# Two chained triangle-multiplication layers as one hand-synchronised kernel: five engine programs over thirteen software-pipelined segments

A Trainium2 kernel in raw Bass, reviewed for correctness before it was run.

## The reference

~~~python
import numpy as np
import jax
import jax.numpy as jnp
def _softmax(x, axis=-1):
    return jax.nn.softmax(x, axis=axis)
def _gelu(x):
    return jax.nn.gelu(x, approximate=True)
def _silu(x):
    return jax.nn.silu(x)
def _sigmoid(x):
    return jax.nn.sigmoid(x)
def _layernorm(x, axis=-1, eps=1e-05):
    m = jnp.mean(x, axis=axis, keepdims=True)
    v = jnp.var(x, axis=axis, keepdims=True)
    return (x - m) / jnp.sqrt(v + eps)
def _scatter_add(tgt, idx, src, axis=0):
    return tgt.at[idx].add(src)
def _segment_sum(src, seg, n):
    return jax.ops.segment_sum(src, seg, n)
kernel_name = 'mk_conv_seq_d2_conv_nhwc128_r2_6e53fd'
def setup_inputs(seed: int=0):
    np.random.seed(seed)
    _w = jnp.asarray
    def _rec_inputs():
        import jax
        import jax.numpy as jnp
        _gk = jax.random.key(seed)
        x = -0.000125 + 0.9999 * jax.random.normal(jax.random.fold_in(_gk, 1), (1, 256, 256, 64), jnp.float32)
        return x
    x = _rec_inputs()
    def _L0_conv_setup():
        import jax, jax.numpy as jnp
        import numpy as np
        C_Z = 64
        C_HID = 64
        def _layer_norm(x, w, b, eps=1e-05):
            mu = jnp.mean(x, axis=-1, keepdims=True)
            var = jnp.mean(jnp.square(x - mu), axis=-1, keepdims=True)
            return (x - mu) * jax.lax.rsqrt(var + eps) * w + b
        key = jax.random.key(seed)
        ks = jax.random.split(key, 8)
        B, N = (1, 256)
        z = jax.random.normal(ks[0], (B, N, N, C_Z), dtype=jnp.float32)
        mask = jnp.ones((B, N, N), dtype=jnp.float32)
        s = 0.02
        params = {'ln_w': jnp.ones((C_Z,), jnp.float32), 'ln_b': jnp.zeros((C_Z,), jnp.float32), 'W_ap': jax.random.normal(ks[1], (C_Z, C_HID), jnp.float32) * s, 'b_ap': jnp.zeros((C_HID,), jnp.float32), 'W_ag': jax.random.normal(ks[2], (C_Z, C_HID), jnp.float32) * s, 'b_ag': jnp.zeros((C_HID,), jnp.float32), 'W_bp': jax.random.normal(ks[3], (C_Z, C_HID), jnp.float32) * s, 'b_bp': jnp.zeros((C_HID,), jnp.float32), 'W_bg': jax.random.normal(ks[4], (C_Z, C_HID), jnp.float32) * s, 'b_bg': jnp.zeros((C_HID,), jnp.float32), 'W_z': jax.random.normal(ks[5], (C_HID, C_Z), jnp.float32) * s, 'b_z': jnp.zeros((C_Z,), jnp.float32)}
        return {'z': z, 'mask': mask, **params}
    _L0_conv_all = _L0_conv_setup()
    _L0_conv_in = {k: v for k, v in _L0_conv_all.items() if k in ('mask', 'ln_w', 'ln_b', 'W_ap', 'b_ap', 'W_ag', 'b_ag', 'W_bp', 'b_bp', 'W_bg', 'b_bg', 'W_z', 'b_z')}
    del _L0_conv_all
    def _L1_conv_setup():
        import jax, jax.numpy as jnp
        import numpy as np
        EPS = 1e-05
        def _layernorm(x, w, b):
            m = jnp.mean(x, axis=-1, keepdims=True)
            v = jnp.mean(jnp.square(x - m), axis=-1, keepdims=True)
            return (x - m) * jax.lax.rsqrt(v + EPS) * w + b
        key = jax.random.key(seed)
        ks = jax.random.split(key, 8)
        N, S, Z, E = (1, 256, 64, 64)
        scale = 0.02
        return {'pair_repr': jax.random.normal(ks[0], (N, S, S, Z), dtype=jnp.float32), 'ln1_w': jnp.ones((Z,), jnp.float32), 'ln1_b': jnp.zeros((Z,), jnp.float32), 'left1': jax.random.normal(ks[1], (Z, E), jnp.float32) * scale, 'left2': jax.random.normal(ks[2], (Z, E), jnp.float32) * scale, 'right1': jax.random.normal(ks[3], (Z, E), jnp.float32) * scale, 'right2': jax.random.normal(ks[4], (Z, E), jnp.float32) * scale, 'ln2_w': jnp.ones((E,), jnp.float32), 'ln2_b': jnp.zeros((E,), jnp.float32), 'out_w': jax.random.normal(ks[5], (E, Z), jnp.float32) * scale, 'gate': jax.random.normal(ks[6], (Z, Z), jnp.float32) * scale}
    _L1_conv_all = _L1_conv_setup()
    _L1_conv_in = {k: v for k, v in _L1_conv_all.items() if k in ('ln1_w', 'ln1_b', 'left1', 'left2', 'right1', 'right2', 'ln2_w', 'ln2_b', 'out_w', 'gate')}
    del _L1_conv_all
    return {'x': x, 'L0_conv_mask': _L0_conv_in['mask'], 'L0_conv_ln_w': _L0_conv_in['ln_w'], 'L0_conv_ln_b': _L0_conv_in['ln_b'], 'L0_conv_W_ap': _L0_conv_in['W_ap'], 'L0_conv_b_ap': _L0_conv_in['b_ap'], 'L0_conv_W_ag': _L0_conv_in['W_ag'], 'L0_conv_b_ag': _L0_conv_in['b_ag'], 'L0_conv_W_bp': _L0_conv_in['W_bp'], 'L0_conv_b_bp': _L0_conv_in['b_bp'], 'L0_conv_W_bg': _L0_conv_in['W_bg'], 'L0_conv_b_bg': _L0_conv_in['b_bg'], 'L0_conv_W_z': _L0_conv_in['W_z'], 'L0_conv_b_z': _L0_conv_in['b_z'], 'L1_conv_ln1_w': _L1_conv_in['ln1_w'], 'L1_conv_ln1_b': _L1_conv_in['ln1_b'], 'L1_conv_left1': _L1_conv_in['left1'], 'L1_conv_left2': _L1_conv_in['left2'], 'L1_conv_right1': _L1_conv_in['right1'], 'L1_conv_right2': _L1_conv_in['right2'], 'L1_conv_ln2_w': _L1_conv_in['ln2_w'], 'L1_conv_ln2_b': _L1_conv_in['ln2_b'], 'L1_conv_out_w': _L1_conv_in['out_w'], 'L1_conv_gate': _L1_conv_in['gate']}
def reference(x, L0_conv_mask, L0_conv_ln_w, L0_conv_ln_b, L0_conv_W_ap, L0_conv_b_ap, L0_conv_W_ag, L0_conv_b_ag, L0_conv_W_bp, L0_conv_b_bp, L0_conv_W_bg, L0_conv_b_bg, L0_conv_W_z, L0_conv_b_z, L1_conv_ln1_w, L1_conv_ln1_b, L1_conv_left1, L1_conv_left2, L1_conv_right1, L1_conv_right2, L1_conv_ln2_w, L1_conv_ln2_b, L1_conv_out_w, L1_conv_gate):
    import jax
    import jax.numpy as jnp
    def _L0_conv_ref(z, mask, ln_w, ln_b, W_ap, b_ap, W_ag, b_ag, W_bp, b_bp, W_bg, b_bg, W_z, b_z):
        import jax, jax.numpy as jnp
        import numpy as np
        C_Z = 64
        C_HID = 64
        def _layer_norm(x, w, b, eps=1e-05):
            mu = jnp.mean(x, axis=-1, keepdims=True)
            var = jnp.mean(jnp.square(x - mu), axis=-1, keepdims=True)
            return (x - mu) * jax.lax.rsqrt(var + eps) * w + b
        z_norm = _layer_norm(z, ln_w, ln_b)
        m = mask[..., None]
        a = (z_norm @ W_ap + b_ap) * jax.nn.sigmoid(z_norm @ W_ag + b_ag) * m
        b = (z_norm @ W_bp + b_bp) * jax.nn.sigmoid(z_norm @ W_bg + b_bg) * m
        out = jnp.einsum('bikc,bkjc->bijc', a, b)
        return z + (out @ W_z + b_z)
    def _L1_conv_ref(pair_repr, ln1_w, ln1_b, left1, left2, right1, right2, ln2_w, ln2_b, out_w, gate):
        import jax, jax.numpy as jnp
        import numpy as np
        EPS = 1e-05
        def _layernorm(x, w, b):
            m = jnp.mean(x, axis=-1, keepdims=True)
            v = jnp.mean(jnp.square(x - m), axis=-1, keepdims=True)
            return (x - m) * jax.lax.rsqrt(v + EPS) * w + b
        residual = pair_repr
        x = _layernorm(pair_repr, ln1_w, ln1_b)
        left = jax.nn.sigmoid(x @ left1) * (x @ left2)
        right = jax.nn.sigmoid(x @ right1) * (x @ right2)
        p = jnp.einsum('nsre,nkre->nske', left, right)
        p = _layernorm(p, ln2_w, ln2_b)
        g = jax.nn.sigmoid(jnp.einsum('nsrz,zy->nsry', x, gate))
        q = jnp.einsum('nrse,ez->nsrz', p, out_w) * g
        return residual + q
    def _gn(v, G=32, eps=1e-05):
        B_, H_, W_, C_ = v.shape
        g = v.reshape(B_, H_, W_, G, C_ // G)
        m = jnp.mean(g, axis=(1, 2, 4), keepdims=True)
        s = jnp.var(g, axis=(1, 2, 4), keepdims=True)
        return ((g - m) / jnp.sqrt(s + eps)).reshape(v.shape)
    def _ln_c(v, eps=1e-06):
        m = jnp.mean(v, axis=-1, keepdims=True)
        s = jnp.var(v, axis=-1, keepdims=True)
        return (v - m) / jnp.sqrt(s + eps)
    def _ln_t(v, eps=1e-05):
        m = jnp.mean(v, axis=-1, keepdims=True)
        s = jnp.var(v, axis=-1, keepdims=True)
        return (v - m) / jnp.sqrt(s + eps)
    def _to_tokens(v):
        B_, H_, W_, C_ = v.shape
        return v.reshape(B_, H_ * W_, C_)
    def _from_tokens(t, like):
        return t.reshape(like.shape)
    x = _L0_conv_ref(x, L0_conv_mask, L0_conv_ln_w, L0_conv_ln_b, L0_conv_W_ap, L0_conv_b_ap, L0_conv_W_ag, L0_conv_b_ag, L0_conv_W_bp, L0_conv_b_bp, L0_conv_W_bg, L0_conv_b_bg, L0_conv_W_z, L0_conv_b_z)
    x = _L1_conv_ref(x, L1_conv_ln1_w, L1_conv_ln1_b, L1_conv_left1, L1_conv_left2, L1_conv_right1, L1_conv_right2, L1_conv_ln2_w, L1_conv_ln2_b, L1_conv_out_w, L1_conv_gate)
    return x
_drawn_inputs = setup_inputs
def setup_inputs(seed=0):
    import zlib
    import numpy as np
    out = dict(_drawn_inputs(seed))
    spreads = {'L0_conv_ln_w': (1.0, 0.6),
     'L0_conv_ln_b': (0.0, 0.313),
     'L0_conv_b_ap': (0.0, 0.1),
     'L0_conv_b_ag': (0.0, 2.0),
     'L0_conv_b_bp': (0.0, 0.1),
     'L0_conv_b_bg': (0.0, 0.8),
     'L0_conv_b_z': (0.0, 0.1),
     'L1_conv_ln1_w': (1.0, 0.6),
     'L1_conv_ln1_b': (0.0, 0.291),
     'L1_conv_ln2_w': (1.0, 0.6),
     'L1_conv_ln2_b': (0.0, 0.8)}
    factors = {'L0_conv_W_ag': 8.0,
     'L0_conv_W_bg': 8.0,
     'L1_conv_left1': 8.0,
     'L1_conv_right1': 8.0,
     'L1_conv_gate': 8.0}
    for name, (base, spread) in spreads.items():
        noise = np.random.default_rng([zlib.crc32(name.encode()), seed]).standard_normal(out[name].shape)
        drawn = base * np.exp(spread * noise) if base else spread * noise
        out[name] = jnp.asarray(drawn.astype(out[name].dtype))
    for name, factor in factors.items():
        out[name] = (out[name] * factor).astype(out[name].dtype)
    return out
~~~

## The kernel

A first version; none has passed the check yet.

The kernel computes both layers in one launch on a 256×256×64 tensor. It normalises columns, turns them into a feature-major bf16 high/low form in DRAM, projects and gates them, contracts per channel, and applies the output projection and residual. Thirteen segments overlap the normalisation of one quadrant with the generation and contraction of another. Each engine walks the same step grid with its own lags, and counting semaphores preloaded with `START` order the engines. Buffers are aliased (`gt` on `split`, `gchunk`/`gspread` on `xt` and `masks`) so that everything fits in SBUF.

~~~python
from contextlib import ExitStack
import concourse.bass as bass
from concourse import mybir
F32 = mybir.dt.float32
BF16 = mybir.dt.bfloat16
ALU = mybir.AluOpType
ACT = mybir.ActivationFunctionType
P = 128
C = 64
N = 256
HALVES = N // P
EPS = 1e-5
COLS = 8
STEPS = P // COLS
GRP = 16
GROUPS = P // GRP
CHUNKS = HALVES * GROUPS
UNROLL = 4
LAG = 4
CG = 8
START = 4
def after(step):
    return START + 1 + step
SEGMENTS = [
    dict(norm=("z", 0, 0), gen=None, contract=False),
    dict(norm=("z", 1, 0), gen=None, contract=False),
    dict(norm=("z", 0, 1), gen=(0, "rhs", "col", 0), contract=False),
    dict(norm=("z", 1, 1), gen=(0, "lhs", "row", 0), contract=True),
    dict(norm=("x", 0, 0), gen=(0, "lhs", "row", 1), contract=True),
    dict(norm=("x", 1, 0), gen=(0, "rhs", "col", 1), contract=True),
    dict(norm=("x", 1, 1), gen=(0, "lhs", "row", 0), contract=True),
    dict(norm=("x", 0, 1), gen=(1, "lhs", "row", 1), contract=False),
    dict(norm=None, gen=(1, "rhs", "row", 1), contract=True),
    dict(norm=("p", 1, 1), gen=(1, "rhs", "row", 0), contract=True),
    dict(norm=("p", 1, 0), gen=(1, "lhs", "row", 0), contract=True),
    dict(norm=("p", 0, 0), gen=(1, "rhs", "row", 1), contract=True),
    dict(norm=("p", 0, 1), gen=None, contract=False),
]
X_BASE = 4 * STEPS
P_BASE = 8 * STEPS
GROUPS_C = C // CG
def number_segments():
    m = k = e = rows = cols = 0
    for seg in SEGMENTS:
        seg.update(m0=m, k0=k, e0=e, rows0=rows, cols0=cols)
        m += STEPS if seg["norm"] else 0
        k += CHUNKS if seg["gen"] else 0
        rows += CHUNKS if seg["gen"] and seg["gen"][2] == "row" else 0
        cols += CHUNKS if seg["gen"] and seg["gen"][2] == "col" else 0
        e += GROUPS_C if seg["contract"] else 0
number_segments()
ROUNDS = STEPS // UNROLL
def walk(eng, seg, body, before_tail=None):
    def looking_back(r, j):
        def at(lag):
            back = j < lag
            r1, j1 = (r - 1, j - lag + UNROLL) if back else (r, j - lag)
            if isinstance(r, int) and not 0 <= r1 < ROUNDS:
                return None
            return r1, j1
        return at
    for j in range(UNROLL):
        body(looking_back(0, j))
    with eng.Fori(1, ROUNDS, 1) as r:
        for j in range(UNROLL):
            body(looking_back(r, j))
    if before_tail:
        before_tail()
    if seg["norm"]:
        for j in range(LAG):
            body(looking_back(ROUNDS, j), tail=True)
def number(r, j):
    return UNROLL * r + j
def triangle_layers(nc, x, mask, ln_w, ln_b, W_ap, b_ap, W_ag, b_ag, W_bp, b_bp, W_bg, b_bg,
                    W_z, b_z, ln1_w, ln1_b, left1, left2, right1, right2, ln2_w, ln2_b, out_w,
                    gate, out):
    x3, out3 = x[0], out[0]
    xt_dram = [nc.dram_tensor(f"xt{n}", [HALVES, P, GROUPS, N, GRP], BF16).ap() for n in range(2)]
    x1_dram = nc.dram_tensor("x1", [N, N, C], F32).ap()
    with ExitStack() as ctx:
        def sb(name, shape, dt=F32):
            return ctx.enter_context(nc.sbuf_tensor(name, shape, dt))
        def sem(name):
            return ctx.enter_context(nc.semaphore(name))
        operand = {"lhs": sb("lhs", [P, HALVES, C, P]), "rhs": sb("rhs", [P, HALVES, C, P])}
        quad = sb("quad", [P, P, C])
        chunk = sb("chunk", [P, 2, P * GRP], BF16)
        sig = sb("sig", [P, 2, COLS, C])
        masks = sb("masks", [P, 2, HALVES, N])
        mask_kj, mask_ki = masks[:, 0], masks[:, 1]
        xin = sb("xin", [P, 4, COLS, C])
        xc = sb("xc", [P, 2, COLS, C])
        split = sb("split", [P, 2, COLS, 2, C], BF16)
        gt = split[:, :, :, :, :].bitcast(F32).rearrange("p b t a c -> p b t (a c)")
        xt = sb("xt", [P, 2, GROUPS, GRP, GRP], BF16)
        gchunk = xt[:, 0].rearrange("p g j r -> p (g j r)")
        gspread = [xt[:, 1].rearrange("p g j r -> p (g j r)"),
                   masks[:, :, :, :].rearrange("p a h n -> p (a h n)").bitcast(BF16)]
        opair = sb("opair", [P, COLS // 2, P])
        stats = sb("stats", [P, 2, COLS, 3])
        rstd = sb("rstd", [P, 2, COLS])
        var = sb("var", [P, 2, COLS])
        ident = sb("ident", [P, P])
        ident_b = sb("ident_b", [P, P], BF16)
        ones_b = sb("ones_b", [P, P], BF16)
        w_lhs = [sb(f"w_lhs{n}", [P, 2, 2 * C], BF16) for n in range(2)]
        w_rhs = [sb(f"w_rhs{n}", [P, 2, 2 * C], BF16) for n in range(2)]
        w_gate = sb("w_gate", [P, 2, C], BF16)
        w_out = [sb(f"w_out{n}", [P, P]) for n in range(2)]
        bz_rows = sb("bz_rows", [P, C], BF16)
        ln2 = sb("ln2", [P, 2])
        eps = sb("eps", [P, 1])
        minus_half = sb("minus_half", [P, COLS])
        banks = [ctx.enter_context(nc.psum_tensor(f"bank{n}", [P, 2, 512], F32)) for n in range(2)]
        ps_t = ctx.enter_context(nc.psum_tensor("ps_t", [P, COLS // 2, P], F32))
        ps_w = ctx.enter_context(nc.psum_tensor("ps_w", [P, COLS, C], F32))
        ps_x = ctx.enter_context(nc.psum_tensor("ps_x", [P, 2, COLS, P], BF16))
        ps_g = ps_x[:, 0].bitcast(F32)
        loaded = sem("loaded")
        zeroed = sem("zeroed")
        idents = sem("idents")
        prep_v, prep_pe = sem("prep_v"), sem("prep_pe")
        ready = sem("ready")
        x_landed = [sem(f"x_landed{n}") for n in range(4)]
        x_stored = [sem(f"x_stored{n}") for n in range(4)]
        chunk_landed = [sem(f"chunk_landed{n}") for n in range(2)]
        cols_landed, gchunk_landed = sem("cols_landed"), sem("gchunk_landed")
        cols_spread, gate_spread = sem("cols_spread"), sem("gate_spread")
        xt_stored = [sem(f"xt_stored{n}") for n in range(2)]
        stats_done, centred, std_done = sem("stats_done"), sem("centred"), sem("std_done")
        var_done, rstd_done = sem("var_done"), sem("rstd_done")
        normed, high_done, low_done = sem("normed"), sem("high_done"), sem("low_done")
        x_turned, xt_done = sem("x_turned"), sem("xt_done")
        projected, gated, masked, made = sem("projected"), sem("gated"), sem("masked"), sem("made")
        contracted, quad_done = sem("contracted"), sem("quad_done")
        paired, turned, turned_out = sem("paired"), sem("turned"), sem("turned_out")
        mixed, added = sem("mixed"), sem("added")
        gate_mm, gate_sig, scaled, summed = (sem("gate_mm"), sem("gate_sig"), sem("scaled"),
                                             sem("summed"))
        scratch = quad[:, :, :].rearrange("p j c -> p (j c)")
        at = [0]
        def temp(rows, width):
            at[0] += width
            return scratch[0:rows, at[0] - width:at[0]]
        sets = [
            (w_lhs[0], W_ag, W_ap, b_ag, b_ap, 0), (w_rhs[0], W_bg, W_bp, b_bg, b_bp, 0),
            (w_lhs[1], right1, right2, None, None, 1), (w_rhs[1], left1, left2, None, None, 1),
            (w_gate, gate, None, None, None, 1),
        ]
        raw = [temp(C, C if s[2] is None else 2 * C) for s in sets]
        scaled_w = [temp(C, C if s[2] is None else 2 * C) for s in sets]
        bias_row = [temp(1, 2 * C) if s[3] is not None else None for s in sets]
        norm_w = [temp(C, 1) for _ in range(2)]
        norm_b = [temp(C, 1) for _ in range(2)]
        fold = temp(C, P)
        put_bias = [temp(C, P) for _ in range(2)]
        bz = temp(P, C)
        bz_rest = [temp(P, C) for _ in range(2)]
        bz_part = [temp(P, C // 2).bitcast(BF16) for _ in range(3)]
        prep_ps = [banks[0][:, 0, 0:2 * C], banks[0][:, 1, 0:2 * C], banks[1][:, 0, 0:2 * C],
                   banks[1][:, 1, 0:2 * C], ps_w[:, 0:2, :].rearrange("p a c -> p (a c)")]
        def column(v):
            return v.rearrange("(c a) -> c a", a=1)
        def row(v):
            return v.rearrange("(a c) -> a c", a=1)
        loads = []
        for n, (dst, wg, wv, bg, bv, layer) in enumerate(sets):
            loads.append((raw[n][:, 0:C], wg))
            if wv is not None:
                loads.append((raw[n][:, C:2 * C], wv))
            if bg is not None:
                loads += [(bias_row[n][:, 0:C], row(bg)), (bias_row[n][:, C:2 * C], row(bv))]
        for n, (w, b) in enumerate([(ln_w, ln_b), (ln1_w, ln1_b)]):
            loads += [(norm_w[n], column(w)), (norm_b[n], column(b))]
        for n, v in enumerate((ln2_w, ln2_b)):
            loads += [(ln2[h * C:(h + 1) * C, n:n + 1], column(v)) for h in range(2)]
        loads.append((bz, row(b_z).broadcast_to([P, C])))
        loads.append((mask_kj[:, :, :], mask[0].rearrange("(h p) j -> p h j", p=P)))
        loads_diag = [(w_out[n][h * C:(h + 1) * C, h * C:(h + 1) * C], w)
                      for n, w in enumerate((W_z, out_w)) for h in range(2)]
        LOADED = 16 * (len(loads) + len(loads_diag))
        block = ctx.enter_context(nc.Block())
        @block.sync
        def _(sp):
            for s in x_stored:
                sp.sem_inc(s, 16)
            for dst, src in loads:
                sp.dma_start(dst, src).then_inc(loaded, 16)
            sp.wait_ge(zeroed, 1)
            for dst, src in loads_diag:
                sp.dma_start(dst, src).then_inc(loaded, 16)
            def load_x(seg, r, j):
                kind, rh, ch = seg["norm"]
                m = seg["m0"] + number(r, j)
                if kind != "p":
                    sp.wait_ge(centred, after(m - 4))
                if kind != "z":
                    sp.wait_ge(x_stored[j], 16 * (r + (seg["m0"] - X_BASE) // 4 + 1))
                src = (x1_dram if kind == "p" else x3)
                sp.dma_start(xin[:, j], src[rh * P:(rh + 1) * P, bass.ds(ch * P + COLS * number(r, j), COLS), :]
                             ).then_inc(x_landed[j], 16)
            def load_chunk(seg, r, j):
                layer, _, kind, half = seg["gen"]
                group, other = 2 * r + j // 2, j % 2
                buf = chunk[:, j % 2 if kind == "row" else 0]
                if kind == "col" and not (isinstance(r, int) and (r, j) == (0, 0)):
                    sp.wait_ge(cols_spread, after(seg["cols0"] + number(r, j) - 1))
                else:
                    sp.wait_ge(projected, after(2 * (seg["k0"] + number(r, j) - 2) + 1))
                if kind == "row":
                    src = xt_dram[layer][half, :, bass.ds(group, 1), other * P:(other + 1) * P, :]
                    dst = buf.rearrange("p (g j r) -> p g j r", g=1, r=GRP)
                else:
                    src = xt_dram[layer][other, :, :, bass.ds(half * P + GRP * group, GRP), :]
                    dst = buf.rearrange("p (g j r) -> p g j r", g=GROUPS, r=GRP)
                sp.dma_start(dst, src).then_inc(chunk_landed[j % 2] if kind == "row" else cols_landed,
                                                16)
            def load_gate(seg, r, j):
                _, rh, ch = seg["norm"]
                sp.wait_ge(gate_spread, after((seg["m0"] - P_BASE) // 2 + 2 * r + j // 2 - 1))
                sp.dma_start(gchunk.rearrange("p (g j r) -> p g j r", g=GROUPS, r=GRP),
                             xt_dram[1][rh, :, :, bass.ds(ch * P + COLS * number(r, j), GRP), :]
                             ).then_inc(gchunk_landed, 16)
            def store_x(seg, r, j):
                kind, rh, ch = seg["norm"]
                m = seg["m0"] + number(r, j)
                if kind == "x":
                    sp.wait_ge(added, after(m - X_BASE))
                    dst = x1_dram
                else:
                    sp.wait_ge(summed, after(m - P_BASE))
                    dst = out3
                sp.dma_start(dst[rh * P:(rh + 1) * P, bass.ds(ch * P + COLS * number(r, j), COLS), :],
                             xin[:, j]).then_inc(x_stored[j], 16)
            def store_xt(seg, r, j):
                kind, rh, ch = seg["norm"]
                sp.wait_ge(xt_done, after(seg["m0"] + number(r, j)))
                sp.dma_start(xt_dram[kind == "x"][rh, :, :, bass.ds(ch * P + COLS * UNROLL * r + COLS * (j - 1), GRP), :],
                             xt[:, j // 2]).then_inc(xt_stored[j // 2], 16)
            def wait_stored(seg):
                pairs = min(seg["m0"], P_BASE) // 4
                if pairs:
                    for n in range(2):
                        sp.wait_ge(xt_stored[n], 16 * pairs)
                if seg["m0"] > X_BASE:
                    for n in range(4):
                        sp.wait_ge(x_stored[n], 16 + 16 * (seg["m0"] - X_BASE) // 4)
            for n, seg in enumerate(SEGMENTS):
                wait_stored(seg)
                if n and SEGMENTS[n - 1]["gen"] and SEGMENTS[n - 1]["gen"][2] == "col":
                    sp.wait_ge(projected, after(2 * seg["k0"] - 1))
                def body(at, tail=False, seg=seg):
                    if seg["gen"] and at(0):
                        load_chunk(seg, *at(0))
                    if not seg["norm"]:
                        return
                    kind = seg["norm"][0]
                    if at(0):
                        load_x(seg, *at(0))
                        if kind == "p" and at(0)[1] % 2 == 0:
                            load_gate(seg, *at(0))
                    if kind == "x" and at(2):
                        store_x(seg, *at(2))
                    if kind == "p" and at(4):
                        store_x(seg, *at(4))
                    if kind != "p" and at(4) and at(4)[1] % 2 == 1:
                        store_xt(seg, *at(4))
                walk(sp, seg, body)
            for n in range(4):
                sp.wait_ge(x_stored[n], 16 + 16 * (3 * 4 * STEPS - X_BASE) // 4)
        @block.gpsimd
        def _(pool):
            g = nc.gpsimd
            for s in (centred, masked, summed, var_done):
                pool.sem_inc(s, START)
            g.memset(ident[:, :], 0.0).then_inc(idents, 1)
            for n in range(2):
                last = g.memset(w_out[n][:, :], 0.0)
            last.then_inc(zeroed, 1)
            g.memset(minus_half[:, :], -0.5)
            g.memset(eps[:, :], EPS)
            g.memset(ones_b[:, :], 1.0)
            pool.wait_ge(idents, 1)
            g.affine_select(out=ident[:, :], in_=ident[:, :], compare_op=ALU.not_equal, fill=1.0,
                            base=0, pattern=[[-1, P]], channel_multiplier=1).then_inc(idents, 1)
            pool.wait_ge(ready, 1)
            def mask_gate(seg, r, j):
                layer, op, kind, half = seg["gen"]
                group, other = 2 * r + j // 2, j % 2
                table = mask_ki if kind == "row" else mask_kj
                for s in range(2):
                    pool.wait_ge(gated, after(2 * (seg["k0"] + number(r, j)) + s))
                    col = half * P + GRP * group + COLS * s
                    m8 = table[:, other, bass.ds(col, COLS)].unsqueeze(2)
                    g.tensor_tensor(sig[:, s], sig[:, s], m8.broadcast_to([P, COLS, C]),
                                    ALU.mult).then_inc(masked, 1)
            def centre(seg, r, j):
                kind = seg["norm"][0]
                m, h = seg["m0"] + number(r, j), j % 2
                pool.wait_ge(stats_done, after(m))
                if kind == "p":
                    pool.wait_ge(turned, after(m - X_BASE - 2))
                else:
                    pool.wait_ge(low_done, after(m - 2))
                use_pow = not sqrt_on_act(seg)
                lo = 0 if kind == "p" else 1
                if kind == "p":
                    src = quad[:, bass.ds(COLS * number(r, j), COLS), :]
                else:
                    src = xin[:, j]
                last = g.tensor_tensor(xc[:, h, :, lo:], src[:, :, lo:],
                                       stats[:, h, :, 1:2].broadcast_to([P, COLS, C - lo]),
                                       ALU.subtract)
                if use_pow:
                    g.tensor_scalar(var[:, h], stats[:, h, :, 2], 1.0 / C, EPS, ALU.mult,
                                    ALU.add).then_inc(var_done, 1)
                    pool.wait_ge(var_done, after(m - POW_BASE))
                    last = g.tensor_tensor(rstd[:, h], var[:, h], minus_half[:, :], ALU.pow)
                last.then_inc(centred, 1)
            def add_residual(seg, r, j):
                m, h = seg["m0"] + number(r, j), j % 2
                pool.wait_ge(scaled, after(m - P_BASE))
                pool.wait_ge(x_landed[j], landed(seg, r))
                g.tensor_tensor(xin[:, j], xin[:, j], gt[:, h], ALU.add).then_inc(summed, 1)
            for seg in SEGMENTS:
                def gen_part(r, j, seg=seg):
                    if seg["gen"] and seg["gen"][0] == 0:
                        mask_gate(seg, r, j)
                def body(at, tail=False, seg=seg):
                    if at(1) and not tail:
                        gen_part(*at(1))
                    if not seg["norm"]:
                        return
                    if at(1):
                        centre(seg, *at(1))
                    if seg["norm"][0] == "p" and at(4):
                        add_residual(seg, *at(4))
                walk(pool, seg, body, before_tail=lambda: gen_part(ROUNDS - 1, UNROLL - 1))
        @block.scalar
        def _(act):
            a = nc.scalar
            for s in (std_done, high_done, gated, quad_done, paired, turned_out, gate_sig):
                act.sem_inc(s, START)
            act.wait_ge(ready, 1)
            def gates(seg, r, j):
                for s in range(2):
                    n = 2 * (seg["k0"] + number(r, j)) + s
                    act.wait_ge(projected, after(n))
                    act.wait_ge(made, after(n - 2))
                    v = banks[s][:, :, :].rearrange("p b (t c) -> p (b t) c", c=2 * C)
                    a.activation(sig[:, s], v[:, :, 0:C], ACT.Sigmoid).then_inc(gated, 1)
            def std(seg, r, j):
                m, h = seg["m0"] + number(r, j), j % 2
                act.wait_ge(stats_done, after(m))
                act.wait_ge(normed, after(m - 2))
                a.activation(var[:, h], stats[:, h, :, 2], ACT.Sqrt, scale=1.0 / C,
                             bias=eps[:, :]).then_inc(std_done, 1)
            def high(seg, r, j):
                m, h = seg["m0"] + number(r, j), j % 2
                act.wait_ge(normed, after(m))
                act.wait_ge(x_turned, after(m - 2))
                a.activation(split[:, h, :, 0, 1:], xc[:, h, :, 1:], ACT.Copy
                             ).then_inc(high_done, 1)
            def pair_up(seg, r, j):
                o = seg["m0"] - X_BASE + number(r, j)
                act.wait_ge(mixed, after(o - 1))
                a.activation(opair[:, :, :].rearrange("p a (b c) -> p (a b) c", c=C),
                             quad[:, bass.ds(COLS * number(r, j), COLS), :], ACT.Copy).then_inc(paired, 1)
            def turn_out(seg, r, j):
                o = seg["m0"] - X_BASE + number(r, j)
                act.wait_ge(turned, after(o))
                if seg["norm"][0] == "x":
                    a.activation(opair[:, :, :], ps_t[:, :, :], ACT.Copy).then_inc(turned_out, 1)
                else:
                    act.wait_ge(mixed, after(o - 1))
                    a.activation(opair[:, :, :], ps_t[:, :, :], ACT.Identity, scale=ln2[:, 0:1],
                                 bias=ln2[:, 1:2]).then_inc(turned_out, 1)
            def gate_out(seg, r, j):
                n, h = seg["m0"] - P_BASE + number(r, j), j % 2
                act.wait_ge(gate_mm, after(n))
                act.wait_ge(summed, after(n - 2))
                a.activation(gt[:, h], ps_g.rearrange("p t c -> p (t c)").rearrange("p (t c) -> p t c", c=C),
                             ACT.Sigmoid).then_inc(gate_sig, 1)
            for seg in SEGMENTS:
                kind = seg["norm"] and seg["norm"][0]
                if kind == "x":
                    act.wait_ge(quad_done, after(seg["e0"] - 1))
                if kind == "p":
                    act.wait_ge(x_turned, after(P_BASE - 1))
                def gen_part(r, j, seg=seg):
                    if seg["gen"]:
                        gates(seg, r, j)
                def body(at, tail=False, seg=seg, kind=kind):
                    if kind == "x" and at(0):
                        pair_up(seg, *at(0))
                    if at(1) and not tail:
                        gen_part(*at(1))
                    if kind == "x" and at(0):
                        turn_out(seg, *at(0))
                    if sqrt_on_act(seg) and at(1):
                        std(seg, *at(1))
                    if kind in ("z", "x") and at(2):
                        high(seg, *at(2))
                    if kind == "p" and at(2):
                        turn_out(seg, *at(2))
                    if kind == "p" and at(3):
                        gate_out(seg, *at(3))
                def quadrant(seg=seg, gen_part=gen_part, kind=kind):
                    gen_part(ROUNDS - 1, UNROLL - 1)
                    if not seg["contract"]:
                        return
                    if kind == "p":
                        act.wait_ge(centred, after(seg["m0"] + STEPS - 1))
                    if seg["e0"] == 4 * GROUPS_C:
                        pass
                    for e in range(seg["e0"], seg["e0"] + GROUPS_C):
                        act.wait_ge(contracted, after(e))
                        c0 = (e - seg["e0"]) * CG
                        a.activation(quad[:, :, c0:c0 + CG],
                                     banks[e % 2][:, :, :].rearrange("p b (c j) -> p j (b c)", j=P),
                                     ACT.Copy).then_inc(quad_done, 1)
                walk(act, seg, body, before_tail=quadrant)
        @block.vector
        def _(dve):
            v = nc.vector
            for s in (stats_done, rstd_done, normed, low_done, xt_done, made, added, scaled,
                      cols_spread, gate_spread):
                dve.sem_inc(s, START)
            chain = [0]
            def link(ins):
                chain[0] += 1
                ins.then_inc(prep_v, 1)
                dve.wait_ge(prep_v, chain[0])
            for h in range(2):
                v.memset(split[:, h, :, 0, 0:1], 1.0)
                v.memset(split[:, h, :, 1, 0:1], 0.0)
            v.memset(fold, 0.0)
            for n in range(2):
                v.memset(put_bias[n], 0.0)
            link(v.memset(bz_rows[:, :], 0.0))
            dve.wait_ge(idents, 2)
            v.tensor_copy(ident_b[:, :], ident[:, :])
            for h in range(2):
                last = v.tensor_copy(fold[:, h * C + 1:(h + 1) * C], ident[0:C, 1:C])
            link(last)
            for h in range(2):
                v.memset(fold[0:1, h * C + 1:(h + 1) * C], -1.0)
            dve.wait_ge(loaded, LOADED)
            for n in range(2):
                v.tensor_copy(put_bias[n][:, 0:1], norm_b[n])
            for n, s in enumerate(sets):
                last = v.tensor_scalar(scaled_w[n], raw[n], norm_w[s[5]], None, ALU.mult)
            link(last)
            PREPARED = chain[0]
            link(v.tensor_copy(bz_part[0], bz))
            link(v.tensor_tensor(bz_rest[0], bz, bz_part[0], ALU.subtract))
            link(v.tensor_copy(bz_part[1], bz_rest[0]))
            link(v.tensor_tensor(bz_rest[1], bz_rest[0], bz_part[1], ALU.subtract))
            link(v.tensor_copy(bz_part[2], bz_rest[1]))
            for n in range(3):
                v.tensor_copy(bz_rows[32 * n:32 * n + 1, :], bz_part[n][32 * n:32 * n + 1, :])
            dve.wait_ge(prep_pe, 1)
            for n, s in enumerate(sets):
                w = C if s[2] is None else 2 * C
                last = v.tensor_copy(s[0][:, 0, :], prep_ps[n][:, 0:w])
            v.tensor_copy(mask_ki[:, 0, :], ps_t[:, 0:2, :].rearrange("p a b -> p (a b)"))
            v.tensor_copy(mask_ki[:, 1, :], ps_t[:, 2:4, :].rearrange("p a b -> p (a b)"))
            link(v.memset(rstd[:, :, :], 0.0))
            for n, s in enumerate(sets):
                w = C if s[2] is None else 2 * C
                last = v.tensor_tensor(s[0][:, 1, :], prep_ps[n][:, 0:w], s[0][:, 0, :],
                                       ALU.subtract)
            last.then_inc(ready, 1)
            def spread(dst, src):
                return v.tensor_copy(dst.rearrange("p (j g r) -> p j g r", g=GROUPS, r=GRP),
                                     src.rearrange("p (g j r) -> p j g r", g=GROUPS, r=GRP))
            def spread_cols(seg, r, j):
                c = seg["cols0"] + number(r, j)
                dve.wait_ge(cols_landed, 16 * (c + 1))
                dve.wait_ge(projected, after(2 * (seg["k0"] + number(r, j) - 1) + 1))
                spread(chunk[:, 1], chunk[:, 0]).then_inc(cols_spread, 1)
            def spread_gate(seg, r, j):
                w = (seg["m0"] - P_BASE) // 2 + 2 * r + j // 2
                dve.wait_ge(gchunk_landed, 16 * (w + 1))
                dve.wait_ge(gate_mm, after(2 * w - 3))
                spread(gspread[j // 2], gchunk).then_inc(gate_spread, 1)
            def make(seg, r, j):
                layer, op, kind, half = seg["gen"]
                group, other = 2 * r + j // 2, j % 2
                for s in range(2):
                    dve.wait_ge(masked if layer == 0 else gated, after(2 * (seg["k0"] + number(r, j)) + s))
                    dst = operand[op][:, other, :, bass.ds(GRP * group + COLS * s, COLS)]
                    ps = banks[s][:, :, :].rearrange("p b (t c) -> p c (b t)", c=2 * C)
                    v.tensor_tensor(dst, ps[:, C:2 * C, :], sig[:, s].rearrange("p t c -> p c t"),
                                    ALU.mult).then_inc(made, 1)
            def statistics(seg, r, j):
                kind = seg["norm"][0]
                m, h = seg["m0"] + number(r, j), j % 2
                dve.wait_ge(centred, after(m - 2))
                if kind == "z":
                    dve.wait_ge(x_landed[j], landed(seg, r))
                if kind == "x":
                    dve.wait_ge(added, after(m - X_BASE))
                for c in range(0, COLS, 2):
                    if kind == "p":
                        src = quad[:, bass.ds(COLS * number(r, j) + c, 2), :]
                    else:
                        src = xin[:, j, c:c + 2, :]
                    last = v.bn_stats(stats[:, h, c:c + 2, :].rearrange("p a s -> p (a s)"),
                                      src.rearrange("p a c -> p c a"))
                last.then_inc(stats_done, 1)
            def add(seg, r, j):
                dve.wait_ge(mixed, after(seg["m0"] - X_BASE + number(r, j)))
                dve.wait_ge(x_landed[j], landed(seg, r))
                v.tensor_tensor(xin[:, j], xin[:, j], ps_w[:, :, :], ALU.add).then_inc(added, 1)
            def normalise(seg, r, j):
                m, h = seg["m0"] + number(r, j), j % 2
                dve.wait_ge(centred, after(m))
                if sqrt_on_act(seg):
                    dve.wait_ge(std_done, after(m))
                    v.reciprocal(rstd[:, h], var[:, h]).then_inc(rstd_done, 1)
                    dve.wait_ge(rstd_done, after(m))
                lo = 0 if seg["norm"][0] == "p" else 1
                v.tensor_tensor(xc[:, h, :, lo:], xc[:, h, :, lo:],
                                rstd[:, h].unsqueeze(2).broadcast_to([P, COLS, C - lo]),
                                ALU.mult).then_inc(normed, 1)
            def low(seg, r, j):
                m, h = seg["m0"] + number(r, j), j % 2
                dve.wait_ge(high_done, after(m))
                v.tensor_tensor(split[:, h, :, 1, 1:], xc[:, h, :, 1:], split[:, h, :, 0, 1:],
                                ALU.subtract).then_inc(low_done, 1)
            def xt_out(seg, r, j):
                m, h = seg["m0"] + number(r, j), j % 2
                dve.wait_ge(x_turned, after(m))
                if not (isinstance(m, int) and m < 4):
                    dve.wait_ge(xt_stored[j // 2], 16 * (seg["m0"] // 4 + r))
                v.tensor_copy(xt[:, j // 2, :, COLS * h:COLS * (h + 1), :].rearrange("p g j r -> p j g r"),
                              ps_x[:, h].rearrange("p j (g r) -> p j g r", r=GRP)).then_inc(xt_done, 1)
            def scale(seg, r, j):
                n, h = seg["m0"] - P_BASE + number(r, j), j % 2
                dve.wait_ge(gate_sig, after(n))
                dve.wait_ge(mixed, after(seg["m0"] - X_BASE + number(r, j)))
                v.tensor_tensor(gt[:, h], ps_w[:, :, :], gt[:, h], ALU.mult).then_inc(scaled, 1)
            for seg in SEGMENTS:
                kind = seg["norm"] and seg["norm"][0]
                if seg["e0"]:
                    dve.wait_ge(contracted, after(seg["e0"] - 1))
                    if kind == "p":
                        dve.wait_ge(quad_done, after(seg["e0"] - 1))
                def gen_part(r, j, seg=seg):
                    if seg["gen"]:
                        make(seg, r, j)
                def body(at, tail=False, seg=seg, kind=kind):
                    if seg["gen"] and seg["gen"][2] == "col" and at(0):
                        spread_cols(seg, *at(0))
                    if at(1) and not tail:
                        gen_part(*at(1))
                    if kind == "p" and at(1) and at(1)[1] % 2 == 0:
                        spread_gate(seg, *at(1))
                    if kind == "x" and at(0):
                        add(seg, *at(0))
                    if kind and at(0):
                        statistics(seg, *at(0))
                    if kind and at(1):
                        normalise(seg, *at(1))
                    if kind in ("z", "x"):
                        if at(2):
                            low(seg, *at(2))
                        if at(4):
                            xt_out(seg, *at(4))
                    if kind == "p" and at(3):
                        scale(seg, *at(3))
                walk(dve, seg, body, before_tail=lambda: gen_part(ROUNDS - 1, UNROLL - 1))
        @block.tensor
        def _(pe):
            mm = nc.tensor.matmul
            for s in (x_turned, projected, contracted, turned, mixed, gate_mm):
                pe.sem_inc(s, START)
            PREPARED = 4
            pe.wait_ge(prep_v, PREPARED)
            pe.wait_ge(loaded, LOADED)
            for n, s in enumerate(sets):
                w = C if s[2] is None else 2 * C
                dst = prep_ps[n][:, 0:w]
                mm(dst, fold, scaled_w[n], start=True, stop=False)
                mm(dst, put_bias[s[5]], raw[n], start=False, stop=s[3] is None)
                if s[3] is not None:
                    mm(dst, ident[0:1, :], bias_row[n], start=False, stop=True)
            for kh in range(HALVES):
                for ih in range(HALVES):
                    last = nc.tensor.transpose(ps_t[:, 2 * kh + ih, :],
                                               mask_kj[:, ih, kh * P:(kh + 1) * P], ident[:, :])
            last.then_inc(prep_pe, 1)
            pe.wait_ge(ready, 1)
            def project(seg, r, j, s):
                layer, op, kind, half = seg["gen"]
                k = seg["k0"] + number(r, j)
                if s == 0 and kind == "row":
                    pe.wait_ge(chunk_landed[j % 2], 16 * (seg["rows0"] // 2 + 2 * r + j // 2 + 1))
                if s == 0 and kind == "col":
                    pe.wait_ge(cols_spread, after(seg["cols0"] + number(r, j)))
                pe.wait_ge(made, after(2 * k + s - 2))
                w = (w_lhs if op == "lhs" else w_rhs)[layer]
                ps = banks[s][:, :, :].rearrange("p b (t c) -> p (b t) c", c=2 * C)
                for n in range(COLS):
                    vec = COLS * s + n
                    if kind == "row":
                        x_vec = chunk[:, j % 2].rearrange("p (j r) -> p j r", r=GRP)[:, :, vec]
                    else:
                        x_vec = chunk[:, 1].rearrange("p (j r) -> p j r", r=P)[:, vec, :]
                    mm(ps[:, n, :], x_vec, w[:, 0, :], start=True, stop=False)
                    last = mm(ps[:, n, :], x_vec, w[:, 1, :], start=False, stop=True)
                last.then_inc(projected, 1)
            def contract(seg):
                pe.wait_ge(made, after(2 * (seg["k0"] + CHUNKS) - 1))
                for e in range(seg["e0"], seg["e0"] + GROUPS_C):
                    pe.wait_ge(quad_done, after(e - 2))
                    for n in range(CG):
                        c = (e - seg["e0"]) * CG + n
                        dst = banks[e % 2][:, :, :].rearrange("p b (c j) -> p (b c) j", j=P)[:, n]
                        for kh in range(HALVES):
                            last = mm(dst, operand["lhs"][:, kh, c, :], operand["rhs"][:, kh, c, :],
                                      start=kh == 0, stop=kh == HALVES - 1)
                    last.then_inc(contracted, 1)
            def turn(seg, r, j):
                o = seg["m0"] - X_BASE + number(r, j)
                pe.wait_ge(turned_out, after(o - 1))
                if seg["norm"][0] == "x":
                    pe.wait_ge(paired, after(o))
                    src = opair[:, :, :]
                else:
                    pe.wait_ge(normed, after(seg["m0"] + number(r, j)))
                    src = xc[:, j % 2].rearrange("p (a b) c -> p a (b c)", b=2)
                for n in range(COLS // 2):
                    last = nc.tensor.transpose(ps_t[:, n, :], src[:, n, :], ident[:, :])
                last.then_inc(turned, 1)
            def mix(seg, r, j):
                o = seg["m0"] - X_BASE + number(r, j)
                pe.wait_ge(turned_out, after(o))
                if seg["norm"][0] == "x":
                    layer = 0
                    pe.wait_ge(added, after(o - 1))
                    mm(ps_w[:, :, :], ones_b[:, :],
                       bz_rows[:, :].unsqueeze(1).broadcast_to([P, COLS, C]), start=True, stop=True)
                else:
                    layer = 1
                    pe.wait_ge(scaled, after(o - 4 * STEPS - 1))
                for n in range(COLS // 2):
                    last = mm(ps_w[:, 2 * n:2 * n + 2, :], opair[:, n, :], w_out[layer][:, :],
                              start=layer == 1, stop=True,
                              skip_group_check=layer == 0)
                last.then_inc(mixed, 1)
            def turn_x(seg, r, j):
                m, h = seg["m0"] + number(r, j), j % 2
                pe.wait_ge(low_done, after(m))
                pe.wait_ge(xt_done, after(m - 2))
                for n in range(COLS):
                    last = nc.tensor.transpose(ps_x[:, h, n, :],
                                               split[:, h, n].rearrange("p a c -> p (a c)"),
                                               ident_b[:, :])
                last.then_inc(x_turned, 1)
            def gate_product(seg, r, j):
                n, h = seg["m0"] - P_BASE + number(r, j), j % 2
                if h == 0:
                    pe.wait_ge(gate_spread, after((seg["m0"] - P_BASE) // 2 + 2 * r + j // 2))
                pe.wait_ge(gate_sig, after(n - 1))
                g3 = ps_g.rearrange("p t c -> p (t c)").rearrange("p (t c) -> p t c", c=C)
                for c in range(COLS):
                    x_vec = gspread[j // 2].rearrange("p (j r) -> p j r", r=P)[:, COLS * h + c, :]
                    mm(g3[:, c, :], x_vec, w_gate[:, 0, :], start=True, stop=False)
                    last = mm(g3[:, c, :], x_vec, w_gate[:, 1, :], start=False, stop=True)
                last.then_inc(gate_mm, 1)
            for seg in SEGMENTS:
                kind = seg["norm"] and seg["norm"][0]
                if seg["gen"] and seg["e0"]:
                    pe.wait_ge(quad_done, after(seg["e0"] - 1))
                if kind == "p":
                    pe.wait_ge(xt_done, after(P_BASE - 1))
                def body(at, tail=False, seg=seg, kind=kind):
                    if kind == "x" and at(0):
                        turn(seg, *at(0))
                    if kind == "p" and at(2):
                        turn(seg, *at(2))
                    if seg["gen"] and at(0):
                        project(seg, *at(0), 0)
                    if kind == "x" and at(0):
                        mix(seg, *at(0))
                    if kind == "p" and at(2):
                        gate_product(seg, *at(2))
                    if seg["gen"] and at(0):
                        project(seg, *at(0), 1)
                    if kind == "p" and at(2):
                        mix(seg, *at(2))
                    if kind in ("z", "x") and at(3):
                        turn_x(seg, *at(3))
                walk(pe, seg, body,
                     before_tail=lambda: contract(seg) if seg["contract"] else None)
SQRT_STEPS = sum(STEPS for s in SEGMENTS if s["norm"] and s["norm"][0] == "z" and not s["gen"])
POW_BASE = SQRT_STEPS
def sqrt_on_act(seg):
    return bool(seg["norm"]) and seg["norm"][0] == "z" and not seg["gen"]
def landed(seg, r):
    return 16 * (seg["m0"] // 4 + r + 1)
_INS = ['x', 'L0_conv_mask', 'L0_conv_ln_w', 'L0_conv_ln_b', 'L0_conv_W_ap', 'L0_conv_b_ap',
        'L0_conv_W_ag', 'L0_conv_b_ag', 'L0_conv_W_bp', 'L0_conv_b_bp', 'L0_conv_W_bg',
        'L0_conv_b_bg', 'L0_conv_W_z', 'L0_conv_b_z', 'L1_conv_ln1_w', 'L1_conv_ln1_b',
        'L1_conv_left1', 'L1_conv_left2', 'L1_conv_right1', 'L1_conv_right2', 'L1_conv_ln2_w',
        'L1_conv_ln2_b', 'L1_conv_out_w', 'L1_conv_gate']
_OUTS = [((1, 256, 256, 64), 'float32')]
def kernel(**inputs):
    import numpy as _np
    import concourse.bacc as _bacc
    from concourse import mybir as _mybir
    from concourse.bass_utils import run_bass_kernel_spmd as _run
    nc = _bacc.Bacc("TRN2", target_bir_lowering=False, num_devices=1)
    arrays, args = {}, []
    for name in _INS:
        a = _np.ascontiguousarray(inputs[name])
        arrays[f"in_{name}_dram"] = a
        args.append(nc.dram_tensor(f"in_{name}_dram", a.shape, _mybir.dt.from_np(a.dtype), kind="ExternalInput").ap())
    for i, (shape, dtype) in enumerate(_OUTS):
        dt = _mybir.dt.from_np(_np.dtype(dtype))
        args.append(nc.dram_tensor(f"out_{i}_dram", shape, dt, kind="ExternalOutput").ap())
    triangle_layers(nc, *args)
    r = _run(nc, [arrays], core_ids=[0])
    got = tuple(r.results[0][f"out_{i}_dram"] for i in range(len(_OUTS)))
    return got[0]
~~~

## The check

The check is the build for the chip, then a run in the instruction-level simulator with its race detector on. The run must end, and the outputs must be finite and agree with the reference within bounds. The ways it can end:

A. it passes
B. a data race: two accesses to the same memory (SBUF, PSUM or DRAM) that nothing orders, a PSUM bank conflict among them
C. a semaphore race: a wait that different increments can meet, or an increment or clear that is not ordered with a wait and can change what the wait sees
D. deadlock or hang: instructions wait on each other for ever, whether the build finds the cycle, the simulator stops, or the run times out
E. NaN or inf turns up in an output or on the way
F. wrong values: finite, but they differ from the reference by more than the check allows
G. a read of memory that was never written or still holds another tile's data, or an access out of bounds
H. the build refuses the kernel: no space, an operand or instruction that the hardware rules do not allow, or a check of the builder such as low-precision accumulation
I. the chip stops the program with an error

## The review, before the run

**Space.** The SBUF tensors add up to about 211.7 KB per partition, against roughly 208 KiB (212,992 B) usable according to the Trainium skill's SBUF page. That is tight but fits. PSUM uses 4 + 1 + 1 + 2 = 8 banks.

**Algebra and layout: safe.**
- Row and column chunks put the contracted index on partitions for both layers.
- Layer 1 uses `right` as lhs, so `quad` is already transposed for the `nrse -> nsrz` output.
- `fold` absorbs the dropped channel 0, and `split[..., 0, 0:1] = 1.0` carries the bias.
- Segment order supplies every operand half before its contraction.

**Preparation: safe.** `prep_v` reaches 4 before `prep_pe` is needed. The `loaded` total is waited in full, and Pool, ACT and PE pass `ready`, which DVE raises.

**PSUM: safe.**
- `banks[s]`: PE waits `made` for 2k+s-2, and ACT reads before DVE through `gated`. Contraction waits for the last `made`, and later projection waits `quad_done`.
- `ps_t`, `ps_w` and `ps_x` are guarded by `turned_out`, `added`/`scaled` and `xt_done`.
- The `ps_w` bias matmul covers the whole bank with `start=True` before the accumulating ones.

**SBUF reuse in z and x segments: safe.**
- `xc` waits `low_done(m-2)`, `stats` waits `centred(m-2)`, and `split` waits `x_turned(m-2)`.
- `xt` waits `xt_stored` at `16*(m0//4+r)`.
- `chunk` changes between row and column use behind the extra `projected` wait.
- The aliases are taken over only after `x_turned`/`xt_done` reach P_BASE-1, or after `wait_stored` and `gchunk_landed`.

**Engine order in z and x segments: no cycle found.** At step n, PE `project(n)` needs `make(n-1)`. That needs `gates(n-1)` and, in layer 0, `mask_gate(n-1)`; all of them depend on PE step n-1. The contraction sits between ACT's last `gates` and its tail copies, and it closes.

**`xin` and `x_stored`: the place that deserves the least trust.** For x and p segments `load_x` runs `sp.wait_ge(x_stored[j], 16 * (r + (seg["m0"] - X_BASE) // 4 + 1))`. At step (r, j) this demands that the store of step (r-1, j), four steps back, has completed.

- x segments: `if kind == "x" and at(2): store_x(...)` issues the store of step n-4 at step n-2, two steps before `load_x(n)` needs it. In segment 4 at r=1 the wait is 32, which is 16 preloaded plus one store. This works.
- p segments: `if kind == "p" and at(4): store_x(seg, *at(4))` issues the store of step n-4 at step n itself. In the same `body`, `load_x(seg, *at(0))` stands above it.

Numbers for segment 9 (`m0`=128), first trip of the loop, r=1, j=0:
- The wait is 16·(1 + 16 + 1) = 288.
- `x_stored[0]` holds 16 preloaded plus 16 stores from the four x segments at 16 each, which is 272.
- The missing 16 can come only from the store of p step (0, 0). `at(4)` gives `None` in round 0 and first yields (0, 0) at (1, 0), after the load.

SP executes its waits in order, so it stops at that `wait_ge` and never reaches the store that would release it. No other instruction increments `x_stored`. Pool's `summed` being ready does not help, since the store belongs to SP. The other engines then starve: SP no longer loads chunks or gate data, PE stops on `chunk_landed`, and the rest follow.

The segment-start `wait_stored` does not rescue this, because it covers only stores of earlier segments. Either the p stores must precede the load in the body or the store lag must shrink.

**What could fail earlier.**
- Build legality is less certain for Pool `tensor_tensor` with `ALU.pow`, `bn_stats` on an interleaved two-vector view, and the empty Pool loop in segment 8.
- `x_stored` mixes an SP preload with DMA increments. The preload precedes every store in SP order, so no ambiguous wait follows.
- No unordered access was found before segment 9. Uninitialised reads look closed: channel 0 of `xc` is skipped while `lo` is 1.

Chances: A 2, B 5, C 2, D 79, E 1, F 2, G 2, H 6, I 1.

Forecast: D.

## The result

The version deadlocked.

~~~text
DeadlockException: Deadlock detected!
simulate(): machine quiescent with 5 timeline(s) still parked — deadlock:
  core 0 I-17337: parked on SemWait { wait: SyncWait { sync_type: semaphore, id: 110, ant_name: Some("x_stored0"), wait_mode: sem_ge_reg, wait_value: None, wait_reg: Some("SP_tmp_1618") }, receive_overhead_ns: 0 }
  core 0 I-17696: parked on SemWait { wait: SyncWait { sync_type: semaphore, id: 117, ant_name: Some("gchunk_landed"), wait_mode: sem_ge_reg, wait_value: None, wait_reg: Some("DVE_tmp_9060") }, receive_overhead_ns: 11 }
  core 0 I-17862: parked on SemWait { wait: SyncWait { sync_type: semaphore, id: 115, ant_name: Some("chunk_landed1"), wait_mode: sem_ge_reg, wait_value: None, wait_reg: Some("PE_tmp_14904") }, receive_overhead_ns: 12 }
  core 0 I-3740: parked on SemWait { wait: SyncWait { sync_type: semaphore, id: 122, ant_name: Some("stats_done"), wait_mode: sem_ge_reg, wait_value: None, wait_reg: Some("Pool_tmp_3736") }, receive_overhead_ns: 8 }
  core 0 I-5969: parked on SemWait { wait: SyncWait { sync_type: semaphore, id: 132, ant_name: Some("projected"), wait_mode: sem_ge_reg, wait_value: None, wait_reg: Some("Activation_tmp_5965") }, receive_overhead_ns: 4 }
  Core 0: SP waits for an instruction of its own.
  The program has branches, so an instruction said to be still to come may never run.
  Core 0: SP is stuck at I-17337 (FusedRegOps, just before kernel.py:200): x_stored0 (Sem110) is 272 and must be >= 288. SP I-1659 (DMACopy, kernel.py:233) would add 16, but comes 7 instructions after this wait, on the same engine; 7 more instructions would add to it.
  Core 0: PL is stuck at I-3740 (RegisterAlu, just before kernel.py:311): stats_done (Sem122) is 137 and must be >= 138. DVE I-9012 (BNStats, kernel.py:509) adds 1 on each pass of its loop, and DVE is stuck in that loop at I-17696; 27 more instructions would add to it.
  Core 0: ACT is stuck at I-5969 (RegisterAlu, just before kernel.py:351): projected (Sem132) is 238 and must be >= 239. PE I-14931 (Matmult, kernel.py:612) adds 1 on each pass of its loop, and PE is stuck in that loop at I-17862; 39 more instructions would add to it.
  Core 0: PE is stuck at I-17862 (FusedRegOps, just before kernel.py:611): chunk_landed1 (Sem115) is 672 and must be >= 688. SP I-1671 (DMACopy, kernel.py:216) would add 16, but comes 10 instructions after I-17337, where SP is stuck; 9 more instructions would add to it.
[cut]
~~~

## The repair

A later version passed the same check. Against the failing version:

~~~diff
--- before.py
+++ after.py
@@ -255,14 +255,14 @@
                     if not seg["norm"]:
                         return
                     kind = seg["norm"][0]
+                    if kind == "p" and at(0) and at(0)[1] % 2 == 0:
+                        load_gate(seg, *at(0))
+                    if kind == "p" and at(4):
+                        store_x(seg, *at(4))
                     if at(0):
                         load_x(seg, *at(0))
-                        if kind == "p" and at(0)[1] % 2 == 0:
-                            load_gate(seg, *at(0))
                     if kind == "x" and at(2):
                         store_x(seg, *at(2))
-                    if kind == "p" and at(4):
-                        store_x(seg, *at(4))
                     if kind != "p" and at(4) and at(4)[1] % 2 == 1:
                         store_xt(seg, *at(4))
                 walk(sp, seg, body)
~~~

## Why

**The waiter and the holder, in SP code order.** In the failing `body` of the SP program, `load_x(seg, *at(0))` comes first. The p store, `if kind == "p" and at(4): store_x(seg, *at(4))`, comes further down the same body.

For x and p segments `load_x` waits on `sp.wait_ge(x_stored[j], 16 * (r + (seg["m0"] - X_BASE) // 4 + 1))`. This wait protects slot j of the four-slot `xin`: the store of the step four back must be finished before the slot is loaded again. At lag 4 that store is issued in the same body as the load, below it. So SP waits for a store that only SP issues, later in its own stream.

**The arithmetic.** The first p segment has `m0` = 128, and `X_BASE` is 64.
- In round 0 the wait is 16·(0 + 16 + 1) = 272. `x_stored[0]` holds the preloaded 16 plus sixteen x-segment stores on slot 0, 16 + 256 = 272, so the load passes.
- In round 0 `at(4)` returns `None`, so no p store is issued.
- At r=1, j=0 the wait is 288. The increment that would bring it there is the store of p step 0, below the wait.

The tool prints exactly this: `x_stored0 (Sem110) is 272 and must be >= 288`, and `SP waits for an instruction of its own`. The increment `comes 7 instructions after this wait, on the same engine`.

**The other four engines follow from SP standing at p step 4.**
- PE needs `chunk_landed1` at 688 = 16·(40 + 2 + 0 + 1), the chunk of step 5. SP never reached that load.
- ACT needs `projected` at 239 = 5 + 2·(112 + 5), the first half of step 5, which PE has not made.
- DVE waits on `gchunk_landed`. Its `spread_gate` for step 4 comes in body 5, before `statistics` of step 5. The gate load of step 4 stood below `load_x`.
- Pool needs `stats_done` at 138 = 5 + 133, which is `centre` of step 5.

Pool makes that call in body 6, after `add_residual` of steps 0 and 1. So the `summed` count that the step-0 store waits for had already been given. Only SP's own order held that store back.

**The repair.** The line that cures it is the p `store_x` moved above `load_x`. The step n-4 store is now issued before the wait that counts it, and its own wait on `summed` does not depend on this load. The `x_stored` wait is unchanged, so the slot is still protected. This is a cure and does not merely silence the check.

The move of `load_gate` also changes SP order, but the count does not ask for it. The store of step n-4 needs `scale` of that step, which DVE reaches in body n-1. That body needs no gate load later than step n-2. With `load_gate` moved alone, the first p load of round 1 would still stand at 272 against 288. With the store moved alone, the cycle should be gone. Neither half was run on its own.

The evidence does not settle whether the `load_gate` move matters for anything else, such as time. The tool's output is cut, so DVE's count is not shown. The later version passed the whole check, so that check found no second fault behind this one.

## On a chip

It would hang a chip as well: the wait precedes, in one engine's stream, every increment that could still satisfy it, and no timing changes that. This rests on the code and on the Trainium skill's page "Debugging Trainium Hangs", which names an unsatisfiable set of semaphore waits as a cause of kernel hangs.

## The review in hindsight

The forecast was right in both letter and place. The deciding step was to compare the lag of the store with the position of the load for each kind of segment. The x stores, at lag 2, are issued two steps before the load that needs them. The p store is issued "at step n itself", and "In the same `body`, `load_x(seg, *at(0))` stands above it."

The review then put in numbers for segment 9 at r=1, j=0 and got 288 wanted and 272 held, the tool's own figures. It checked that round 0 yields `None` for `at(4)`, that nothing else raises `x_stored`, and that `wait_stored` covers only earlier segments. It also foresaw PE stopping on `chunk_landed`.

Its first remedy, the p stores before the load, is the effective part of the repair. Its second, a shorter store lag, was not run.

## What to carry to other kernels

When an engine both refills a buffer and issues the store that frees it, compare the store's lag with the number of slots. If they are equal, the store must stand above the load in the loop body, because the engine takes its waits in order. Check every kind of segment separately, since here lag 2 worked and lag 4 under the same wait did not. Put numbers in for the first trip that reuses a slot filled earlier in the same segment, since here round 0 passed on the stores of the segments before. Of the waiting engine's own increments, count only those issued before the wait in its stream.
